# A change to a kernel

A Trainium2 kernel in raw Bass. Each change is traced through the code before it is run; then its result is given, and at the end why.

## The inputs

From the reference program:

~~~python
kernel_name = 'mk_gnn_preln_d4_gnn_r64_570b59'
~~~

The reference program's inputs, by name, type and shape:

~~~text
x: float32 [100000, 64]
src: int32 [25000]
dst: int32 [25000]
edge_attr_32: float32 [25000, 32]
L0_gnn_W_msg_w: float32 [64, 160]
L0_gnn_W_msg_b: float32 [64]
L0_gnn_W_w: float32 [128, 160]
L0_gnn_W_b: float32 [128]
L0_gnn_a: float32 [128, 1]
L1_gnn_fc_w: float32 [64, 64]
L1_gnn_fc_b: float32 [64]
L2_gnn_W1: float32 [64, 64]
L2_gnn_b1: float32 [64]
L2_gnn_W2: float32 [64, 64]
L2_gnn_b2: float32 [64]
L3_gnn_W1: float32 [64, 64]
L3_gnn_b1: float32 [64]
L3_gnn_W2: float32 [64, 64]
L3_gnn_b2: float32 [64]
~~~

## The kernel

This version passes the check below. Parts that the changes do not touch are left out, as marked.

~~~python
from contextlib import ExitStack
from functools import partial
import concourse.bass as bass
from concourse import mybir
from concourse.alu_op_type import AluOpType as ALU
F32 = mybir.dt.float32
F16 = mybir.dt.float16
I32 = mybir.dt.int32
U8 = mybir.dt.uint8
ACT = mybir.ActivationFunctionType
AX = mybir.AxisListType
P = 128
# ... lines 13 to 20 left out
COLS = TILES * F
# ... lines 22 to 25 left out
W = GP * P
GT = 4
UR = 1024
NODE_UNITS = -(-N // UR)
# ... lines 30 to 40 left out
LOCALS = GROUPS
UNITS = LOCALS + NODE_UNITS
# ... lines 43 to 48 left out
INSIDE = "CEF"
TICKS = UNITS + 7
# ... lines 51 to 53 left out
def node_ticks(order):
    table, due, done = [], 0.0, 0
    for st, g in order:
        if g == GROUPS - 1:
            due += GAP[st]
        elif g < GROUPS - QUIET[st]:
# ... lines 60 to 64 left out
ORDER = [(st, g) for st in STAGES for g in range(GROUPS)]
TICKS_OF = node_ticks(ORDER)
AHEAD = [t for (st, g), ticks in zip(ORDER, TICKS_OF) for t in ticks if st in "BD" and LOCALS <= t < UNITS]
AHEAD = AHEAD[:len(AHEAD) // 2 * 2]
def own_norm(t):
    return LOCALS <= t < UNITS and t not in AHEAD
# ... lines 71 to 74 left out
def need(eng, sem, value, cap=None):
    if isinstance(value, int):
        if value <= 0:
            return
        if cap is not None:
            value = min(value, cap)
    eng.wait_ge(sem, value)
def sems(nc, ctx, prefix, names):
# ... lines 83 to 85 left out
    for name, _, ring in (n.partition(":") for n in names.split()):
        if ring == "n":
            out[name] = made(name, (1, 2, 3))
        elif ring:
# ... lines 90 to 93 left out
def one(name, ctx, nc):
    sem = nc.alloc_semaphore(name)
# ... lines 96 to 109 left out
def build(nc, A, out):
    with ExitStack() as top:
        def sb(name, shape, dt=F32, ctx=top):
            return ctx.enter_context(nc.sbuf_tensor(name, shape, dt))
        def dram(name, shape, dt=F32):
            return nc.dram_tensor(name, shape, dt).ap()
        bank = [top.enter_context(nc.psum_tensor(f"bank{i}", [P, 512], F32)) for i in range(8)]
        C = dict(
            ident=sb("ident", [P, P]), center=sb("center", [P, P]), mean=sb("mean", [P, P]),
            eps=sb("eps", [P, 1]), wconv=sb("wconv", [P, 4, P]), bias=sb("bias", [P, 4]),
# ... lines 120 to 126 left out
        D = dict(
# ... lines 128 to 131 left out
            res=[dram(f"res{i}", (P, COLS)) for i in range(4)], h3=dram("h3_rows", (P, COLS)))
        D.update(rows=[a[0:P, :] for a in D["slots"]], local=[a[P:2 * P, :] for a in D["slots"]])
# ... lines 134 to 151 left out
def index_phase(K, outer):
    nc, A, C, D, bank = K["nc"], K["A"], K["C"], K["D"], K["bank"]
# ... lines 154 to 162 left out
    with Phase(nc) as ctx:
        def sb(name, shape, dt=F32):
            return ctx.enter_context(nc.sbuf_tensor(name, shape, dt))
# ... lines 166 to 192 left out
        s = sems(nc, ctx, "ix", "first cleared named loaded weights pool v pe act stored spread")
        mark = {}
        with nc.Block() as block:
# ... lines 196 to 198 left out
            def _(v):
# ... lines 200 to 212 left out
                link(v.memset(C["center"][:, :], 0.0))
# ... lines 214 to 216 left out
                for i in range(2):
                    link(v.memset(C["center"][i * F:i * F + F, i * F:i * F + F], -1.0 / F))
# ... lines 219 to 222 left out
                link(v.tensor_tensor(C["center"][:, :], C["center"][:, :], C["ident"][:, :], ALU.add))
# ... lines 224 to 277 left out
                v.wait_ge(s["weights"], NW * 16)
# ... lines 279 to 339 left out
            def _(sp):
                def load(dst_ap, src_ap, sem=s["weights"]):
# ... lines 342 to 373 left out
                for i, name in enumerate(bc):
                    for h in range(2):
                        if i < 4:
                            load(C["bias"][h * F:h * F + F, i:i + 1], A[name].rearrange("(f o) -> f o", o=1))
# ... lines 378 to 402 left out
            def _(pe):
# ... lines 404 to 430 left out
                pe.wait_ge(s["weights"], NW * 16)
# ... lines 432 to 456 left out
def fetch_node_rows(eng, A, C, H, i, at=None):
# ... lines 458 to 465 left out
def front_phase(K, H):
    nc, A, C, D, bank = K["nc"], K["A"], K["C"], K["D"], K["bank"]
    n, un = GROUPS, len(AHEAD) // 2
    R, RH, XR = 4, 16, XRING
    with Phase(nc) as ctx:
        ctx.phase_sems.extend(H["held"])
        def sb(name, shape, dt=F32):
            return ctx.enter_context(nc.sbuf_tensor(f"fr_{name}", shape, dt))
# ... lines 474 to 482 left out
        x2 = sb("x2", [P, 2, W])
# ... lines 484 to 487 left out
        s = sems(nc, ctx, "fr", "zeroed hot far hot_d counted tabled logged rooted stored looked kx2:2 kxd:4 kh:2 x2 edges:2 "
# ... lines 489 to 512 left out
        with nc.Block() as block:
            @block.sync
            def _(sp):
# ... lines 516 to 544 left out
                def keep_rows(g):
                    k, w = g % XR, w_of(g)
                    sp.wait_ge(s["xd_in"][k], landed(g))
                    sp.dma_start(of_group(D["res"][0], g), xin[:, k, w:2 * w]).then_inc(s["kxd"][k], 16)
                def keep_h(g):
                    sp.wait_ge(s["hh"], g + 1)
                    sp.dma_start(of_group(D["local"][0], g), hh[:, g % 2, 0:w_of(g)]).then_inc(s["kh"][g % 2], 16)
                    sp.wait_ge(s["x2"], g + 1)
                    sp.dma_start(of_group(D["lx"], g), x2[:, g % 2, 0:w_of(g)]).then_inc(s["kx2"][g % 2], 16)
# ... lines 554 to 593 left out
            def _(gp):
                for i in range(EARLY, 2 * TILES):
                    g = i // (4 * GP)
                    if i % (4 * GP) == 0 and g >= XR:
                        gp.wait_ge(s["x2"], g - XR + 1)
# ... lines 599 to 672 left out
            def _(act):
                act.preload_act_table_set("natural_log_exp_and_others")
                def hot_d(t):
# ... lines 676 to 678 left out
                    act.activation(d_far[:, t % 2, :], H["io"][:, 0:HI], ACT.Square, bias=H["dhi"][:, c]) \
# ... lines 680 to 683 left out
                    for a, weight in ((d_h1, H["w1"]), (d_h2, H["w2"])):
                        act.activation(a[:, k, :], d_far[:, t % 2, :], ACT.Relu, bias=weight[:, c], scale=-BEYOND) \
                            .then_inc(s["hot_d"], 1)
                def copies(g):
# ... lines 688 to 691 left out
                    act.activation(eT[0:EF, 0:w], bank[6][0:EF, 0:w], ACT.Copy).then_inc(s["e0T"], 1)
                    act.wait_ge(s["h1_t"], g + 1)
                    act.activation(h1T[:, 0:w], bank[4][:, 0:w], ACT.Copy).then_inc(s["h1T"], 1)
                    act.wait_ge(s["hd_t"], g + 1)
                    act.activation(hdT[:, 0:w], bank[4][:, 0:w], ACT.Copy).then_inc(s["hdT"], 1)
                def deviations(g):
# ... lines 698 to 703 left out
                    act.activation(lnv[:, 0:t], var[:, 0:t], ACT.Ln, bias=C["eps"][:, 0:1], scale=1.0 / F) \
# ... lines 705 to 710 left out
                def unit_deviations(g):
                    act.wait_ge(s["uvar"], g + 1)
                    act.activation(ulnv[:, :], uvar[:, :], ACT.Ln, bias=C["eps"][:, 0:1], scale=1.0 / F) \
# ... lines 714 to 716 left out
                def outputs(g):
# ... lines 718 to 721 left out
                    act.activation(logit[:, k, 0:w], bank[6][0:2, 0:w], ACT.Identity, bias=C["c0"][0:2, 0:1]) \
                        .then_inc(s["logit_out"], 1)
                    act.wait_ge(s["msg"], g + 1)
                    act.activation(of_group(C["keep"], g), bank[7][:, 0:w], ACT.Identity, bias=C["bmsg"][:, 0:1]) \
# ... lines 726 to 747 left out
            def _(v):
# ... lines 749 to 757 left out
                def center(g):
                    x = xin[:, g % XR, :]
                    v.wait_ge(s["xs_in"][g % XR], landed(g))
                    v.wait_ge(s["xd_in"][g % XR], landed(g))
                    v.tensor_reduce(mean[:, 0:2 * tiles(g)], rows3(x, g), AX.X, ALU.add).then_inc(s["mean"], 1)
                    v.wait_ge(s["mean"], g + 1)
                    v.scalar_tensor_tensor(rows3(cent, g), wide(mean, g), -1.0 / F, rows3(x, g), ALU.mult, ALU.add) \
                        .then_inc(s["cent"], 1)
# ... lines 766 to 774 left out
                def normalise(g):
                    k = g % 2
                    v.wait_ge(s["rstd"], g + 1)
                    if g >= 2:
                        v.wait_ge(s["h1_t"], g - 1)
                        v.wait_ge(s["hd_t"], g - 1)
                        v.wait_ge(s["kh"][k], g // 2 * 16)
                    v.tensor_copy(factor[:, 0:2 * tiles(g)], rstd[:, 0:2 * tiles(g)]).then_inc(s["factor"], 1)
                    v.wait_ge(s["factor"], g + 1)
                    v.scalar_tensor_tensor(rows3(hh[:, k, :], g), rows3(cent, g), 0.0, wide(factor, g), ALU.max, ALU.mult) \
                        .then_inc(s["hh"], 1)
                    v.wait_ge(s["hh"], g + 1)
                    if g >= 2:
                        v.wait_ge(s["kx2"][k], g // 2 * 16)
                    v.tensor_tensor(x2[:, k, 0:w_of(g)], xin[:, g % XR, 0:w_of(g)], hh[:, k, 0:w_of(g)], ALU.add) \
                        .then_inc(s["x2"], 1)
# ... lines 791 to 811 left out
                for t in range(n + 1):
                    for c in counts(t)[0]:
                        hot(c)
                    if t < n:
                        center(t)
# ... lines 817 to 826 left out
                    if t < n:
                        normalise(t)
# ... lines 829 to 836 left out
def softmax_phase(K):
    nc, C, D, bank = K["nc"], K["C"], K["D"], K["bank"]
    with Phase(nc) as ctx:
        def sb(name, shape, dt=F32):
            return ctx.enter_context(nc.sbuf_tensor(f"sm_{name}", shape, dt))
        logit = sb("logit", [P, 256])
        seam, gap, peak, ends, top = (sb(a, [P, 256]) for a in ("seam", "gap", "peak", "ends", "top"))
        weight, total, share = sb("weight", [P, 256]), sb("total", [P, 256]), sb("share", [P, 256])
# ... lines 845 to 851 left out
        with nc.Block() as block:
            @block.vector
            def _(v):
# ... lines 855 to 909 left out
                forward("sum", total, C["k_same"], weight, C["r_open"], C["k_prod"], (ALU.mult, ALU.add))
                backward("share", share, total)
# ... lines 912 to 915 left out
            def _(pe):
# ... lines 917 to 922 left out
                    pe.matmul(bank[to][0:KP, 0:1], a[0:1, at:at + KP], one_, start=True, stop=True) \
                        .then_inc(s["pe"], 1)
                for up, down, a, b in (("peak", "top", peak, top), ("sum", "share", total, share)):
                    row(up, a, 255)
                    column(up + " carry", carry, 0, 1)
                    column(up + " final", final, 0, 3)
                    row(down, b, 0)
                    column(down + " carry", back, 1, 1)
            @block.scalar
            def _(act):
                act.wait_ge(s["v"], mark["shifted"])
                act.activation(weight[0:KP, :], weight[0:KP, :], ACT.Exp).then_inc(s["act"], 1)
            @block.gpsimd
            def _(gp):
                for t in range(LOOK_FRONT, LOOK_FRONT + LOOK_SOFT):
                    gather_tile(gp, C["found"][:, t, :], D["table"], C["look"][:, t:t + 1]) \
                        .then_inc(s["looked"], 16)
            @block.sync
            def _(sp):
                for h in range(2):
                    sp.dma_start(C["same"][F * h:F * h + F, :], D["same"][h:h + 1, :].broadcast_to([F, HE])) \
                        .then_inc(s["stored"], 16)
                sp.wait_ge(s["v"], mark["att"])
                for h in range(2):
                    sp.dma_start(D["att"][h:h + 1, :].rearrange("o (c k) -> (o c) k", k=256),
                                 share[64 * h:64 * h + ROWS, :]).then_inc(s["stored"], 16)
                sp.wait_ge(s["stored"], 64)
                sp.wait_ge(s["looked"], 16 * LOOK_SOFT)
LOCAL_ROWS = (1, 3, 2, 4)
class Nodes:
# ... lines 953 to 959 stand in the diff
        self.y, self.x4, self.rows = sb("y", 1), sb("x4", 2), sb("rows", 4)
        self.square, self.std = sb("square", 3), sb("std", 2)
        self.mean, self.var, self.lnv, self.rstd = (sb(a, 1, 8) for a in ("mean", "var", "lnv", "rstd"))
        self.s = sems(K["nc"], ctx, "node", "loaded:3 turned x2 res x3 y x4 outT out_rows stored:4 centered:n "
                      "squared:n var:n std:n rstd:n h:n conv1:n act:n conv2:n local_t:4 local_rows:4 mean1 cent1 x2_rows")
    def rows_of(self, a, u):
        first = min((u - LOCALS) * UR, N - UR)
        return a[first:first + UR, :].rearrange("(p r) f -> p r f", r=UR // P)
    def loads(self, u):
        return 16 * (u // 3 + 1)
def node_sync(K, nd, sp):
    s, n, D = nd.s, UNITS, K["D"]
    def load(u):
        need(sp, s["turned"], u - 2)
        if u < LOCALS:
            w = pairs_of(u) * P
            sp.dma_start(nd.x_in[:, u % 3, 0:w], D["lx"][:, u * W:u * W + w]).then_inc(s["loaded"][u % 3], 16)
        elif u in AHEAD:
            at = AHEAD.index(u) * W
            sp.dma_start(nd.x_in[:, u % 3, :], D["nx"][:, at:at + W]).then_inc(s["loaded"][u % 3], 16)
        else:
            sp.dma_start(nd.x_in[:, u % 3, :].rearrange("p (r f) -> p r f", f=F), nd.rows_of(K["A"]["x"], u)) \
                .then_inc(s["loaded"][u % 3], 16)
    def keep_local(kind, u):
        w = pairs_of(u) * P
        sp.wait_ge(s["local_rows"][kind], u + 1)
        sp.dma_start(D["local"][LOCAL_ROWS[kind]][:, u * W:u * W + w], nd.rows[:, kind, 0:w]) \
            .then_inc(s["stored"][kind], 16)
    def write(u):
# ... lines 989 to 1007 left out
def node_tensor(K, nd, pe):
    s, n, C, bank = nd.s, UNITS, K["C"], K["bank"]
# ... lines 1010 to 1017 left out
    def center(i, src, ready, u):
        pe.wait_ge(ready, u + 1)
        need(pe, s["h"][i], u)
        pe.matmul(bank[i][:, :], C["center"][:, :], src, start=True, stop=True).then_inc(s["centered"][i], 1)
# ... lines 1022 to 1033 left out
    def first(t):
        if 0 <= t - 3 < n:
            need(pe, s["x3"], t - 3)
            conv1(2, t - 3)
        if 0 <= t - 2 < n:
            need(pe, s["std"][3], min(t - 4, n))
            need(pe, s["std"][2], t - 2)
            variance(2, t - 2)
        if local(t - 3):
            if local(t - 6):
                pe.wait_ge(s["local_rows"][3], t - 5)
            elif local(t - 4):
                pe.wait_ge(s["local_rows"][2], t - 3)
            else:
                pe.wait_ge(s["x2"], t - 1)
            turn(nd.h[2][:, (t - 3) % 2, :], s["local_t"][0])
    def second(t, between=None):
        if node(t - 6):
            if t - 2 < n:
                pe.wait_ge(s["x2"], t - 1)
# ... lines 1054 to 1057 left out
        if 0 <= t - 5 < n:
            if node(t - 6):
                pe.wait_ge(s["x4"], t - 5 - LOCALS)
            need(pe, s["act"][3], t - 5)
# ... lines 1062 to 1064 left out
        if 0 <= t - 4 < n:
            need(pe, s["std"][2], min(t - 1, n))
            need(pe, s["std"][3], t - 4)
# ... lines 1068 to 1070 left out
                pe.wait_ge(s["local_rows"][0], t - 2)
            else:
                pe.wait_ge(s["local_rows"][3], t - 5)
            turn(nd.h[3][:, (t - 5) % 2, :], s["local_t"][1])
        if 0 <= t - 3 < n:
            conv2(2, t - 3)
        if 0 <= t - 1 < n:
            u = t - 1
            if node(t - 6):
                pe.wait_ge(s["out_rows"], t - 5 - LOCALS)
            elif local(t - 5):
                pe.wait_ge(s["local_rows"][1], t - 4)
            elif local(t - 3):
                pe.wait_ge(s["local_rows"][0], t - 2)
            elif local(t - 6):
                pe.wait_ge(s["local_rows"][3], t - 5)
            elif t >= 2:
                pe.wait_ge(s["x2"], t - 1)
            if not own_norm(u):
                pe.wait_ge(s["loaded"][u % 3], nd.loads(u))
            else:
                pe.wait_ge(s["x2_rows"], norms_until(u) + 1)
            turn(nd.x_in[:, u % 3, :], s["turned"])
        if node(t - 5):
            conv2(3, t - 5)
    def third(t):
        if 0 <= t - 3 < n:
            center(3, nd.x3[:, (t - 3) % 3, :], s["x3"], t - 3)
        if local(t - 3):
# ... lines 1100 to 1106 stand in the diff
            else:
                pe.wait_ge(s["x2"], t)
            pe.wait_ge(s["act"][3], t - 4)
            turn(nd.act[3][:, 0, :], s["local_t"][3])
    return first, second, third
def node_scalar(K, nd, act):
    s, n, C, bank = nd.s, UNITS, K["C"], K["bank"]
    def local(u):
        return 0 <= u < LOCALS
    def log_var(i, u):
        act.wait_ge(s["var"][i], u + 1)
        need(act, s["h"][i], u)
        act.activation(nd.std[:, i - 2, :], bank[4][:, :], ACT.Ln, bias=C["eps"][:, 0:1]) \
            .then_inc(s["std"][i], 1)
    def deviation(i, u):
        act.wait_ge(s["std"][i], u + 1)
        act.activation(nd.std[:, i - 2, :], nd.std[:, i - 2, :], ACT.Exp, scale=-0.5).then_inc(s["rstd"][i], 1)
    def relu(i, u):
        act.wait_ge(s["conv1"][i], u + 1)
        if local(u - 1):
            act.wait_ge(s["local_t"][i], u)
        if u > 0 and i == 2:
            act.wait_ge(s["conv2"][2], u)
        elif u > LOCALS:
            act.wait_ge(s["conv2"][3], u - LOCALS)
        act.activation(nd.act[i][:, 0, :], bank[5 if i == 2 else 1][:, :], ACT.Relu, bias=C["bias"][:, 2 * i - 4:2 * i - 3]) \
            .then_inc(s["act"][i], 1)
    def squares(i, u):
        act.wait_ge(s["centered"][i], u + 1)
        need(act, s["var"][i], u)
# ... lines 1137 to 1140 left out
    def row_deviation(u):
        i = norms_until(u)
        act.wait_ge(s["var"][1], i + 1)
        act.activation(nd.lnv[:, 0, :], nd.var[:, 0, :], ACT.Ln, bias=C["eps"][:, 0:1], scale=1.0 / F) \
            .then_inc(s["std"][1], 1)
        act.wait_ge(s["std"][1], i + 1)
        act.activation(nd.rstd[:, 0, :], nd.lnv[:, 0, :], ACT.Exp, scale=-0.5).then_inc(s["rstd"][1], 1)
    def local_copy(kind, u):
        act.wait_ge(s["local_t"][kind], u + 1)
        need(act, s["stored"][kind], u * 16)
        act.activation(nd.rows[:, kind, :], bank[0][:, :], ACT.Copy).then_inc(s["local_rows"][kind], 1)
    def begin(t):
        if 0 <= t - 3 < n:
            relu(2, t - 3)
        if 0 <= t - 2 < n:
            log_var(2, t - 2)
    def rest(t, between=None):
        if local(t - 3):
            local_copy(0, t - 3)
        if 0 <= t - 2 < n:
            deviation(2, t - 2)
        if LOCALS <= t - 6 < n:
            i = t - 6 - LOCALS
            act.wait_ge(s["outT"], i + 1)
            act.wait_ge(s["stored"][i % 4], 16 * (LOCALS + i // 4))
            act.activation(nd.rows[:, i % 4, :], bank[0][:, :], ACT.Copy).then_inc(s["out_rows"], 1)
        if between:
            between()
        if 0 <= t - 5 < n:
            relu(3, t - 5)
        if 0 <= t - 4 < n:
            log_var(3, t - 4)
        if local(t - 5):
            local_copy(1, t - 5)
        if 0 <= t - 4 < n:
            deviation(3, t - 4)
        if own_norm(t):
            row_squares(t)
        if 0 <= t - 1 < n:
# ... lines 1180 to 1187 stand in the diff
            row_deviation(t)
        if local(t - 3):
            local_copy(2, t - 3)
        if 0 <= t - 1 < n:
            squares(2, t - 1)
        if local(t - 5):
            local_copy(3, t - 5)
    return begin, rest
def node_vector(K, nd, v):
    s, n, C, bank = nd.s, UNITS, K["C"], K["bank"]
    def rows3(a):
        return a.rearrange("p (t f) -> p t f", f=F)
    def wide(col):
        return col[:, 0, :].rearrange("p (t o) -> p t o", o=1).broadcast_to([P, 8, F])
    def normalise(i, u):
        v.wait_ge(s["rstd"][i], u + 1)
        h = nd.h[i][:, u % 2, :]
        need(v, s["conv1"][i], u - 1)
        if 0 <= u - 2 < LOCALS:
            v.wait_ge(s["local_t"][i - 2], u - 1)
        v.scalar_tensor_tensor(h, bank[i][:, :], 0.0, nd.std[:, i - 2, :], ALU.max, ALU.mult).then_inc(s["h"][i], 1)
        return h
    def head(t):
        if own_norm(t):
            i, x = norms_until(t), rows3(nd.x_in[:, t % 3, :])
            v.wait_ge(s["loaded"][t % 3], nd.loads(t))
            v.tensor_reduce(nd.mean[:, 0, :], x, AX.X, ALU.add).then_inc(s["mean1"], 1)
            v.wait_ge(s["mean1"], i + 1)
            v.scalar_tensor_tensor(rows3(nd.cent[:, 0, :]), wide(nd.mean), -1.0 / F, x, ALU.mult, ALU.add) \
# ... lines 1217 to 1233 stand in the diff
            v.wait_ge(s["squared"][1], norms_until(t) + 1)
            v.tensor_reduce(nd.var[:, 0, :], rows3(nd.square[:, 0, :]), AX.X, ALU.add).then_inc(s["var"][1], 1)
        if LOCALS <= t - 5 < n:
            u, i = t - 5, t - 5 - LOCALS
            v.wait_ge(s["conv2"][3], i + 1)
            v.wait_ge(s["h"][3], u + 1)
            v.scalar_tensor_tensor(bank[1][:, :], bank[1][:, :], C["bias"][:, 3:4], nd.h[3][:, u % 2, :],
                                   ALU.add, ALU.add).then_inc(s["y"], 1)
            v.wait_ge(s["y"], i + 1)
            v.wait_ge(s["x3"], u + 1)
            need(v, s["outT"], i - 1)
            v.scalar_tensor_tensor(nd.x4[:, u % 2, :], bank[1][:, :], 0.0, nd.x3[:, u % 3, :],
                                   ALU.max, ALU.add).then_inc(s["x4"], 1)
        if own_norm(t):
            i = norms_until(t)
            v.wait_ge(s["rstd"][1], i + 1)
            v.scalar_tensor_tensor(rows3(nd.h1[:, 0, :]), rows3(nd.cent[:, 0, :]), 0.0, wide(nd.rstd),
                                   ALU.max, ALU.mult).then_inc(s["h"][1], 1)
            v.wait_ge(s["h"][1], i + 1)
            v.tensor_tensor(nd.x_in[:, t % 3, :], nd.x_in[:, t % 3, :], nd.h1[:, 0, :], ALU.add) \
                .then_inc(s["x2_rows"], 1)
    return head, tail
def main_phase(K):
    nc, A, C, D, bank = K["nc"], K["A"], K["C"], K["D"], K["bank"]
    R = 4
    with Phase(nc) as ctx:
        def sb(name, r, shape=W):
            return ctx.enter_context(nc.sbuf_tensor(f"mn_{name}", [P, r, shape], F32))
        nd = Nodes(K, ctx)
        ring, aux, rin = sb("ring", R), sb("aux", 2), sb("rin", 3)
        scaled, fcol = sb("scaled", 1), sb("fcol", 2)
        kv = ctx.enter_context(nc.sbuf_tensor("mn_kv", [2, 2, W], F32))
        total, h = sb("total", 2), sb("h", 2)
        mixed, cent, part, square, x = sb("mixed", 1), sb("cent", 2), sb("part", 1), sb("square", 1), sb("x", 3)
        mean, var, lnv, rstd = (sb(a, r, 8) for a, r in (("mean", 1), ("var", 1), ("lnv", 1), ("rstd", 2)))
        tmp = sb("tmp", 1, 2)
        pad, scales, sums = sb("pad", 2, P), sb("scales", 1, 256), sb("sums", 1, 256)
        val, none, partn, hi = (sb(a, 1, TILES) for a in ("val", "none", "partn", "hi"))
        vi = ctx.enter_context(nc.sbuf_tensor("mn_vi", [P, TILES], I32))
        wi = ctx.enter_context(nc.sbuf_tensor("mn_wi", [P, TILES], I32))
        carry = ctx.enter_context(nc.sbuf_tensor("mn_carry", [1, P], F32))
        final = ctx.enter_context(nc.sbuf_tensor("mn_final", [1, P], F32))
        unit = ctx.enter_context(nc.sbuf_tensor("mn_unit", [1, 1], F32))
        keep = C["keep"]
        s = sems(nc, ctx, "mn", "kv_in:2 aux_in:2 res_in:3 x_kept:3 fetched:4 gs turned total joined fcol_in:2 scaled product "
                 "mixed back part x mean cent squared var lnv rstd h row res stored h_kept:2 sent looked looked_last late late_pe so_kept")
        def w_of(g):
            return pairs_of(g) * P
        def tiles(g):
            return 2 * pairs_of(g)
        def rows3(a, g):
            return a[:, 0:w_of(g)].rearrange("p (t f) -> p t f", f=F)
        def of_group(a, g):
            return a[:, g * W:g * W + w_of(g)]
        def group3(a, g):
            return of_group(a, g).rearrange("p (t f) -> p t f", f=F)
        def wide(col, g, at=0):
            return col[:, at:at + tiles(g)].rearrange("p (t o) -> p t o", o=1).broadcast_to([P, tiles(g), F])
        def scale(col, g):
            return wide(col, g, 2 * GP * g)
        def flat(a):
            return a.rearrange("p (t f) -> (p t) f", f=F)
        n = GROUPS
        order, ticks = ORDER, TICKS_OF
        late_looks = TILES - LOOK_FRONT - LOOK_SOFT
        mark = {}
        def at(st, g):
            return STAGES.index(st) * n + g
        def norm_at(st, g):
            return NORMS.index(st) * n + g
        def x_at(st, g):
            return "ABDF".index(st) * n + g
        def evicted(eng, st, g):
            if st in "CE":
                eng.wait_ge(s["row"], at(st, g) - n + 1)
            elif st == "B":
                eng.wait_ge(s["part"], g + 1)
            else:
                eng.wait_ge(s["x"], x_at(st, g) + 1)
        def gathers(i):
            return 16 * sum(tiles(j % n) for j in range(n, i + 1) if j % R == i % R)
        def fcol_uses(i):
            return sum(1 for j in range(i + 1) if j % 2 == i % 2 and order[j][0] != "B")
        def h_uses(i, k):
            return sum(1 for j in range(i) if j % 2 == k and order[j][0] in "AD")
        with nc.Block() as block:
            @block.vector
            def _(v):
                def gather_sum(st, g):
                    i = at(st, g)
                    k = i % R
                    w = w_of(g)
                    here = ring[:, k, 0:w]
# ... lines 1327 to 1338 left out
                def scan(st, g):
# ... lines 1340 to 1349 left out
                    if g > 0:
                        v.wait_ge(s["total"], i)
                    v.tensor_tensor_scan(total[:, i % 2, 0:w], of_group(C["same"], g), source,
                                         0.0 if g == 0 else total[:, 1 - i % 2, W - 1:W], ALU.mult, ALU.add) \
                        .then_inc(s["total"], 1)
                    if g == n - 1:
                        v.wait_ge(s["total"], i + 1)
                        end = total[:, i % 2, w - 1:w]
# ... lines 1358 to 1361 left out
                    if st in "CDEF":
                        v.wait_ge(s["total"], i + 1)
# ... lines 1364 to 1367 left out
                        v.tensor_tensor(scaled[:, 0, 0:w], total[:, i % 2, 0:w], fcol[:, i % 2, 0:w], ALU.mult) \
                            .then_inc(s["scaled"], 1)
                def center(st, g, xin):
                    i = norm_at(st, g)
                    v.tensor_reduce(mean[:, 0, 0:tiles(g)], xin, AX.X, ALU.add).then_inc(s["mean"], 1)
                    v.wait_ge(s["mean"], i + 1)
                    v.scalar_tensor_tensor(rows3(cent[:, i % 2, :], g), wide(mean[:, 0, :], g), -1.0 / F, xin,
                                           ALU.mult, ALU.add).then_inc(s["cent"], 1)
                def finish(st, g):
# ... lines 1377 to 1379 left out
                    if st in "CE":
# ... lines 1381 to 1383 left out
                    if st == "A":
# ... lines 1385 to 1390 left out
                        center(st, g, rows3(x[:, g % 3, :], g))
# ... lines 1392 to 1399 left out
                    if st in "BD":
# ... lines 1401 to 1404 left out
                        center(st, g, rows3(x[:, k, :], g))
# ... lines 1406 to 1417 left out
                def normalise(st, g):
                    i = norm_at(st, g)
                    w = w_of(g)
                    v.wait_ge(s["rstd"], i + 1)
                    if st == "D" or st == "A" and g >= 2:
                        v.wait_ge(s["h_kept"][at(st, g) % 2], 16 * h_uses(at(st, g), at(st, g) % 2))
                    hb = h[:, at(st, g) % 2, :]
                    v.scalar_tensor_tensor(rows3(hb, g), rows3(cent[:, i % 2, :], g), 0.0, wide(rstd[:, i % 2, :], g),
                                           ALU.max, ALU.mult).then_inc(s["h"], 1)
                    v.wait_ge(s["h"], i + 1)
                    if st in "BD":
                        v.tensor_tensor(group3(keep, g), rows3(hb, g), scale(C["f2m"], g), ALU.mult) \
                            .then_inc(s["row"], 1)
                    if st != "D":
                        v.tensor_tensor(x[:, i % 3, 0:w], x[:, i % 3, 0:w], hb[:, 0:w], ALU.add).then_inc(s["res"], 1)
# ... lines 1433 to 1487 left out
                for i, (st, g) in enumerate(order):
# ... lines 1489 to 1497 left out
                    if g < n - 1:
                        for t in ticks[i][:1]:
                            head(t)
                    if st in "BD" and g > 0:
                        normalise(st, g - 1)
                    if st == "A" and g > 1:
                        normalise(st, g - 2)
                    if g == n - 1:
                        if st == "A":
                            normalise(st, g - 1)
                        finish(st, g)
                        if st in NORMS:
                            variance(st, g)
                            normalise(st, g)
                        if st == "A":
                            late()
                    for t in ticks[i]:
                        if g == n - 1 or t > ticks[i][0]:
# ... lines 1516 to 1518 left out
            def _(sp):
                def fill_kv(st, g):
                    i = at(st, g)
                    if st != "B":
                        if i >= 2 * n + 2:
                            sp.wait_ge(s["scaled"], i - 2 * n - 1)
                        elif i >= 2:
# ... lines 1526 to 1537 left out
                def fill_late(st, g):
# ... lines 1539 to 1541 left out
                    if st in "ABDF":
# ... lines 1543 to 1552 left out
                        sp.dma_start(rin[:, r % 3, 0:w_of(g)], of_group(D["res"]["ABDF".index(st)], g)) \
                            .then_inc(s["res_in"][r % 3], 16)
                def store(st, g):
# ... lines 1556 to 1560 left out
                    elif st != "F":
# ... lines 1562 to 1564 left out
                    if st in NORMS:
# ... lines 1566 to 1568 left out
                        else:
                            sp.wait_ge(s["res"], r + 1)
                        sp.dma_start(of_group(D["res"][NORMS.index(st) + 1], g), x[:, r % 3, 0:w_of(g)]) \
# ... lines 1572 to 1576 left out
                fill_kv(*order[0])
                fill_kv(*order[1])
                fill_late(*order[0])
                load(0)
                load(1)
                for i, (st, g) in enumerate(order):
                    if g < n - 1:
                        for t in ticks[i]:
                            keep_local(t)
                    if st == "A" and g < n - 2:
                        fill_kv(*order[i + 2])
                    elif st != "A" and g < n - 1:
                        fill_kv(*order[i + 1])
                    if st == "A" and g > 1:
                        store(*order[i - 2])
                    if g > 0 and (st != "A" or g == n - 1):
                        store(*order[i - 1])
                    if i + 1 < len(order):
                        if order[i + 1] == ("F", 0):
                            sp.wait_ge(s["h_kept"][0], 16 * h_uses(4 * n, 0))
                            sp.wait_ge(s["h_kept"][1], 16 * h_uses(4 * n, 1))
                        fill_late(*order[i + 1])
                    if g < n - 1:
                        for t in ticks[i]:
                            tick(t)
                    if g == n - 1:
# ... lines 1603 to 1608 left out
                        if i + 1 < len(order):
                            fill_kv(*order[i + 1])
                        for t in ticks[i]:
# ... lines 1612 to 1615 left out
            def _(gp):
                bound_o = limit(gp, "out_limit", N)
                def fetch(st, g):
                    i = at(st, g)
                    k = i % R
                    if st == "B" and g == 0:
                        gp.wait_ge(s["late"], mark["addr"])
                        gp.wait_ge(s["h_kept"][0], 16 * h_uses(n, 0))
                        gp.wait_ge(s["h_kept"][1], 16 * h_uses(n, 1))
                    elif st == "B" and 2 * GP * (g + 1) > TILES - LOOK_LAST >= 2 * GP * g:
                        gp.wait_ge(s["late"], mark["all"])
                    elif g == 0:
                        gp.wait_ge(s["stored"], 16 * (i - n))
                        gp.wait_ge(nd.s["stored"][LOCAL_ROWS.index(STAGES.index(st) - 1)], 16 * LOCALS)
                    if i - R >= n:
                        gp.wait_ge(s["turned"], i - R - n + 1)
                    else:
                        gp.wait_ge(s["total"], i - R + 1)
                    for j in range(tiles(g)):
                        t = 2 * GP * g + j
                        gather_tile(gp, ring[:, k, j * F:j * F + F], flat(D["slots"][STAGES.index(st) - 1]),
                                    C["addr"][:, t:t + 1]).then_inc(s["fetched"][k], 16)
                def send(g):
                    gp.wait_ge(s["row"], at("F", g) - n + 1)
                    for j in range(tiles(g)):
                        t = 2 * GP * g + j
                        gp.indirect_dma_start(
                            out=K["out"], out_offset=bass.IndirectOffsetOnAxis(ap=C["scat"][:, t:t + 1], axis=0),
                            in_=keep[:, t * F:t * F + F], in_offset=None,
                            bounds_check=bound_o, oob_is_err=False).then_inc(s["sent"], 16)
                for j, t in enumerate(range(TILES - late_looks, TILES)):
                    if j % LOOK_PACE == 0 and j > 0:
                        gp.wait_ge(s["x"], j // LOOK_PACE)
                    gather_tile(gp, C["found"][:, t, :], D["table"], C["look"][:, t:t + 1]) \
# ... lines 1650 to 1659 stand in the diff
                               F=C["wconv"][:, 3, :])
                first, second, third = node_tensor(K, nd, pe)
                def turn_rows(i, g):
                    pe.wait_ge(s["gs"], i + 1)
                    if i > n:
                        pe.wait_ge(s["mixed"], i - n)
                    for j in range(pairs_of(g)):
                        c = slice(j * P, j * P + P)
                        last = pe.transpose(bank[6][:, c], ring[:, i % R, c], C["ident"][:, :])
                    last.then_inc(s["turned"], 1)
                def product(i, st, g):
                    w = w_of(g)
                    if st == "B":
                        pe.wait_ge(s["total"], i + 1)
                        if g == n - 1:
                            pe.wait_ge(s["joined"], 4)
                        pe.wait_ge(s["kv_in"][i % 2], 16 * ((i - n) // 2 + 1))
                        pe.matmul(bank[6][:, 0:w], weights[st], total[:, i % 2, 0:w], start=True, stop=False)
                        pe.matmul(bank[6][:, 0:w], C["brow"][:, :], kv[:, i % 2, 0:w], start=False, stop=True) \
                            .then_inc(s["product"], 1)
                        return
                    pe.wait_ge(s["scaled"], i - 2 * n + 1)
                    pe.matmul(bank[6][:, 0:w], weights[st], scaled[:, 0, 0:w], start=True, stop=True) \
                        .then_inc(s["product"], 1)
                def back(i, st, g):
                    if st == "A":
                        pe.wait_ge(s["total"], i + 1)
                        if g == n - 1:
                            pe.wait_ge(s["joined"], 2)
                        source = total[:, i % 2, :]
                    else:
                        pe.wait_ge(s["mixed"], i - n + 1)
                        source = mixed[:, 0, :]
                    if i >= 1:
                        evicted(pe, *order[i - 1])
                    for j in range(pairs_of(g)):
                        c = slice(j * P, j * P + P)
                        last = pe.transpose(bank[7][:, c], source[:, c], C["ident"][:, :])
                    last.then_inc(s["back"], 1)
                def late():
                    eye = C["ident"][0:KP, 0:KP]
                    pe.wait_ge(s["late"], mark["osc"])
                    for j in range(2):
                        last = pe.transpose(bank[6][:, j * P:j * P + P], pad[:, j, :], C["ident"][:, :])
                    last.then_inc(s["late_pe"], 1)
                    pe.wait_ge(s["late"], mark["scan"])
                    pe.matmul(bank[6][0:1, 256:256 + KP], sums[0:KP, 0, 255:256], eye, start=True, stop=True) \
                        .then_inc(s["late_pe"], 1)
                    pe.wait_ge(s["late"], mark["carry"])
                    pe.matmul(bank[6][0:KP, 384:385], carry[0:1, 0:KP], unit[0:1, 0:1], start=True, stop=True) \
                        .then_inc(s["late_pe"], 1)
                    pe.wait_ge(s["late"], mark["carried"])
                    pe.matmul(bank[6][0:KP, 0:1], final[0:1, 0:KP], unit[0:1, 0:1], start=True, stop=True) \
                        .then_inc(s["late_pe"], 1)
                    pe.wait_ge(s["late"], mark["so"])
                for i, (st, g) in enumerate(order):
                    if st in "CEF" or st in "BD" and (g == 0 or not ticks[i - 1]):
                        turn_rows(i, g)
                    if st != "A" and g > 0 and not (st in "BD" and ticks[i - 1]):
                        back(i - 1, st, g - 1)
                    if g < n - 1:
                        for t in ticks[i][:1]:
                            first(t)
                    inside = st in INSIDE and g < n - 1 and len(ticks[i]) > 0
# ... lines 1724 to 1729 left out
                    for t in ticks[i]:
                        if g == n - 1 or t > ticks[i][0]:
                            first(t)
                        second(t, partial(product, i, st, g) if inside and t == ticks[i][0] else None)
                        if st in "BD" and g < n - 1 and t == ticks[i][0]:
                            turn_rows(i + 1, g + 1)
                            back(i, st, g)
                        if st == "A" and g < n - 1 and t == ticks[i][0]:
                            back(i, st, g)
                        third(t)
                    if st == "A" and g < n - 1 and not ticks[i]:
                        back(i, st, g)
            @block.scalar
            def _(act):
                act.preload_act_table_set("natural_log_exp_and_others")
                begin, rest = node_scalar(K, nd, act)
                def squares(i, g):
                    act.wait_ge(s["cent"], i + 1)
                    act.activation(square[:, 0, 0:w_of(g)], cent[:, i % 2, 0:w_of(g)], ACT.Square) \
                        .then_inc(s["squared"], 1)
                def deviation(i, g):
                    act.wait_ge(s["var"], i + 1)
                    act.activation(lnv[:, 0, 0:tiles(g)], var[:, 0, 0:tiles(g)], ACT.Ln, bias=C["eps"][:, 0:1],
                                   scale=1.0 / F).then_inc(s["lnv"], 1)
                    act.wait_ge(s["lnv"], i + 1)
                    act.activation(rstd[:, i % 2, 0:tiles(g)], lnv[:, 0, 0:tiles(g)], ACT.Exp, scale=-0.5) \
                        .then_inc(s["rstd"], 1)
                def mix(i, st, g):
                    act.wait_ge(s["product"], i - n + 1)
                    w, layer = w_of(g), "CDEF".find(st)
                    if st == "B":
                        act.activation(mixed[:, 0, 0:w], bank[6][:, 0:w], ACT.Copy).then_inc(s["mixed"], 1)
                    else:
                        act.activation(mixed[:, 0, 0:w], bank[6][:, 0:w], ACT.Relu if st in "CE" else ACT.Identity,
                                       bias=C["bias"][:, layer:layer + 1]).then_inc(s["mixed"], 1)
                def own_rows(st, g):
                    i = at(st, g)
                    act.wait_ge(s["back"], i + 1)
                    act.wait_ge(s["gs"], i + 1)
                    for j in range(tiles(g)):
                        t = 2 * GP * g + j
                        last = act.activation(keep[:, t * F:t * F + F], bank[7][:, j * F:j * F + F], ACT.Copy,
                                              scale=C["f2m"][:, t:t + 1])
                    last.then_inc(s["row"], 1)
                for i, (st, g) in enumerate(order):
                    if st == "A" and g > 0:
                        squares(norm_at(st, g - 1), g - 1)
                    if st in "CE" and g > 0:
                        own_rows(st, g - 1)
                    if g < n - 1:
                        for t in ticks[i][:1]:
                            begin(t)
                    if st in "BD" and g > 0:
                        squares(norm_at(st, g - 1), g - 1)
                    inside = st in INSIDE and g < n - 1 and len(ticks[i]) > 0
                    if st in "BD" and not inside:
                        mix(i, st, g)
                    if st in NORMS and g > 0:
                        deviation(norm_at(st, g - 1), g - 1)
                    if st in "CEF" and not inside:
                        mix(i, st, g)
                    if st in "CE" and g == n - 1:
                        own_rows(st, g)
                    if st in NORMS and g == n - 1:
                        squares(norm_at(st, g), g)
                        deviation(norm_at(st, g), g)
                    for t in ticks[i]:
                        if g == n - 1 or t > ticks[i][0]:
                            begin(t)
                        rest(t, partial(mix, i, st, g) if inside and t == ticks[i][0] else None)
# ... lines 1800 to 1814 left out
    out = nc.dram_tensor("out_0_dram", (N, F), F32, kind="ExternalOutput").ap()
# ... lines 1816 to 1818 left out
~~~

## The check

Each version is built for the chip and then run in the instruction-level simulator with its race detector on. The run must end, and the outputs must be finite and agree with the reference within bounds. A version can fail by a data race, a semaphore race, a deadlock, NaN or inf, wrong values, a read of memory that it has not written, or a refusal by the build. The simulator fills memory that was never written with NaN and refuses most reads of bytes that still belong to an earlier tile.

## Change 1, to the kernel above

~~~diff
--- before.py
+++ after.py
@@ -953,7 +953,7 @@
     def __init__(self, K, ctx):
         def sb(name, r, shape=W):
             return ctx.enter_context(K["nc"].sbuf_tensor(f"node_{name}", [P, r, shape], F32))
-        self.x_in, self.x2, self.x3 = sb("x_in", 3), sb("x2", 3), sb("x3", 3)
+        self.x_in, self.x2, self.res, self.x3 = sb("x_in", 3), sb("x2", 2), sb("res", 2), sb("x3", 3)
         self.h1, self.cent = sb("h1", 1), sb("cent", 1)
         self.h = {2: sb("h2", 2), 3: sb("h3", 2)}
         self.act = {2: sb("act2", 1), 3: sb("act3", 1)}
@@ -1100,7 +1100,7 @@
             pe.wait_ge(s["x2"], t)
             turn(nd.act[2][:, 0, :], s["local_t"][2])
         if 0 <= t - 1 < n:
-            center(2, nd.x2[:, (t - 1) % 3, :], s["x2"], t - 1)
+            center(2, nd.x2[:, (t - 1) % 2, :], s["x2"], t - 1)
         if local(t - 5):
             if local(t - 3):
                 pe.wait_ge(s["local_rows"][2], t - 2)
@@ -1180,8 +1180,8 @@
             u = t - 1
             act.wait_ge(s["turned"], u + 1)
             need(act, s["centered"][2], u - 1)
-            need(act, s["x3"], u - 2)
-            act.activation(nd.x2[:, u % 3, :], bank[0][:, :], ACT.Copy).then_inc(s["x2"], 1)
+            need(act, s["res"], u - 1)
+            act.activation(nd.x2[:, u % 2, :], bank[0][:, :], ACT.Copy).then_inc(s["x2"], 1)
         if 0 <= t - 3 < n:
             squares(3, t - 3)
         if own_norm(t):
@@ -1217,17 +1217,18 @@
                 .then_inc(s["cent1"], 1)
     def tail(t):
         if 0 <= t - 2 < n:
-            normalise(2, t - 2)
+            u = t - 2
+            h = normalise(2, u)
+            v.wait_ge(s["h"][2], u + 1)
+            v.wait_ge(s["x2"], u + 1)
+            v.tensor_tensor(nd.res[:, u % 2, :], nd.x2[:, u % 2, :], h, ALU.add).then_inc(s["res"], 1)
         if 0 <= t - 3 < n:
             u = t - 3
             v.wait_ge(s["conv2"][2], u + 1)
-            v.wait_ge(s["h"][2], u + 1)
-            v.scalar_tensor_tensor(bank[5][:, :], bank[5][:, :], C["bias"][:, 1:2], nd.h[2][:, u % 2, :],
-                                   ALU.add, ALU.add).then_inc(s["res"], 1)
             v.wait_ge(s["res"], u + 1)
-            v.wait_ge(s["x2"], u + 1)
             need(v, s["centered"][3], u - 2)
-            v.tensor_tensor(nd.x3[:, u % 3, :], bank[5][:, :], nd.x2[:, u % 3, :], ALU.add).then_inc(s["x3"], 1)
+            v.scalar_tensor_tensor(nd.x3[:, u % 3, :], bank[5][:, :], C["bias"][:, 1:2], nd.res[:, u % 2, :],
+                                   ALU.add, ALU.add).then_inc(s["x3"], 1)
         if 0 <= t - 4 < n:
             normalise(3, t - 4)
         if own_norm(t):
@@ -1650,10 +1651,10 @@
                         .then_inc(s["looked"] if t < TILES - LOOK_LAST else s["looked_last"], 16)
                 for st, g in order[n:]:
                     fetch(st, g)
+                for g in range(n):
+                    send(g)
                 for k in range(4):
                     gp.wait_ge(nd.s["stored"][k], 16 * (LOCALS + (NODE_UNITS - k + 3) // 4))
-                for g in range(n):
-                    send(g)
             @block.tensor
             def _(pe):
                 weights = dict(B=C["fc"][:, :], C=C["wconv"][:, 0, :], D=C["wconv"][:, 1, :], E=C["wconv"][:, 2, :],
~~~

### Trace

1. The hunks in order.
 - `Nodes.__init__`: `x2` shrinks from 3 slots to 2, and a new SBUF tensor `res` gets 2 slots of W fp32.
 - `third`: `center(2, …)` reads `x2[(t - 1) % 2]`.
 - `rest`: the copy from bank 0 writes `x2[u % 2]`, and its wait on `x3` (u - 2) becomes a wait on `res` (u - 1).
 - `tail`: `res = x2 + h` is computed at t - 2, and `x3` becomes one `scalar_tensor_tensor` over bank 5, a bias column and `res`. The old in-place write of bank 5 goes.
 - gpsimd in `main_phase`: the `send(g)` loop moves ahead of the four waits on `nd.s["stored"][k]`.

2. Names, shapes and space. `res` is already in the `Nodes` semaphore list ("turned x2 res x3"), and it is now incremented once per unit at one place in `tail`, as before. W columns fill a bank, since `std` of W columns takes `bank[4][:, :]`, so W is 512 and one slot is 2 KiB. The growth is 2 - 1 = 1 slot, 2 KiB per partition. The full total cannot be formed from the printed lines, and the growth is small.

3. Is the 2-slot `x2` overwritten too early? At u = 2 the copy writes slot 0, last holding unit 0. `need(act, s["centered"][2], 1)` says that PE's center of unit 0 is complete, and `need(act, s["res"], 1)` says that the vector's read of unit 0 is complete. At u = 10 the values are 9 and 9, so unit 8 is finished with by both readers. At u = UNITS - 1 the same holds with u - 1. The old later reader, `x3`, no longer reads `x2`. Both printed readers are covered by those two waits.

4. Could those waits form a cycle? In `rest(t)`, u = t - 1, so the wait asks for `res` ≥ t - 2, which is unit t - 3, computed in `tail(t - 1)`. In `tail(t)`, u = t - 2 needs `x2` ≥ t - 1, which is the copy made in `rest(t - 1)`. At t = 2 the first `res` needs `x2` ≥ 1, supplied by `rest(1)`, whose own needs are 0 - 1 and are skipped. Its `rstd` for unit t - 2 comes from `deviation(2, t - 2)` earlier in `rest(t)`, before the `x2` copy of that tick. Each wait points to an earlier tick or an earlier place, so no cycle appears.

5. Slots of `res`. `tail(t)` writes unit t - 2 and then reads unit t - 3 for `x3`; these are opposite parities. Writing unit u reuses the slot of unit u - 2, read by `x3` in `tail(t - 1)`. Between them stands `v.wait_ge(s["h"][2], u + 1)`, met by the completion of `normalise(2, u)`, which follows that read on the same vector queue. The Trainium skill's PSUM page calls the ScalarE/VectorE/GpSimdE queues strict FIFO, so the old read is over. The read itself follows `v.wait_ge(s["res"], u + 1)`, so its bytes are written and landed.

6. The removed block held `h[2]` ≥ u + 1 and `x2` ≥ u + 1. Both now stand before the `res` add, with u the same unit, and `x3` waits for `res`. Slot `h[2][u % 2]` is next written by `normalise(2, u + 2)`. Its old vector reader, the `res` add of unit u, lies before the `x3` of unit u, and `res` ≥ u + 1 has been waited for there in `tail(u + 3)`; `normalise(2, u + 2)` comes in `tail(u + 4)`. Its printed wait on conv1 covers the matmul reader, and the `local_t` wait covers the transpose.

7. Bank 5. The new `x3` reads bank 5 after `conv2[2]` ≥ u + 1. PE's next write is guarded by `need(pe, s["x3"], t - 3)` before `conv1(2, t - 3)`: for unit u, `x3` ≥ u means unit u - 1 has been read. The operands are one PSUM tensor, one SBUF tensor and a [P, 1] scalar, which keeps to the limit of one PSUM tensor input for VectorE.

8. Slots of `x3` still have `need(v, s["centered"][3], u - 2)`. The other reader, `x4` at t - 5, is earlier on the vector: at unit u + 3 the write comes in `tail(u + 6)`, while `x4` of u comes in the head/tail part of tick u + 5. The wait for `conv2[2]` ≥ u + 4 stands between them, and PE raises that count in tick u + 6, after its own wait for `x4` of unit u. The `conv2` and `centered` waits are unchanged by the diff.

9. Now the move of `send`. `send(g)` waits only for `s["row"]` ≥ `at("F", g) - n + 1` and then issues an indirect DMA into `K["out"]`. The old code first waited for `nd.s["stored"][k]` ≥ `16 * (LOCALS + (NODE_UNITS - k + 3) // 4)`, k = 0..3. What do those counts cover? LOCALS come from `keep_local`; the rest are the node units' stores, one per unit into `stored[i % 4]`, fed by `nd.rows[:, i % 4, :]` from `outT`. The body of `write(u)` is left out; `out_rows` and the unit count NODE_UNITS = ceil(N / 1024), with `rows_of` covering all N rows, point to dense stores over the rows of `out`.

10. Does another line order those stores before `send`? `row` is raised by `finish` and `normalise` on the vector and by `own_rows`; F's chain runs through `fetch`, `total`, `scaled`, `product`. `fetch` waits for `nd.s["stored"][…]` ≥ `16 * LOCALS` only, which counts no node store. ACT's `act.wait_ge(s["stored"][i % 4], 16 * (LOCALS + i // 4))` for unit i needs i // 4 earlier stores of that slot, so it never covers the last store of any of the four slots. The last four node stores are thus waited for nowhere printed before `send(0)`; the gpsimd waits now stand after all the sends.

11. Could queue order do it? The stores are on the sync queue and the sends on the gpsimd queue. The Trainium skill's DMA page says nothing orders DMAs across the 16 engines except the completion semaphore. Furthermore `send(0)` waits only for group 0 of F, while ticks of node units can still run at later groups of F (`for t in ticks[i]`), so the node stores may even be issued later.

12. Are the two row sets disjoint? `rows_of` walks every row up to N, with the last unit pulled back to N - UR, while the scatter takes any index up to the bound N. A scattered row lies inside some dense unit, and the scatter is meant to replace it. Rows of the last four units are 4 × 1024 rows, so hits there are to be expected, and a late dense store would also leave the wrong row.

13. Weighing. The `x2`/`res` rewrite closes: its riskiest access, the reuse of `x2[u % 2]`, is closed by `need(act, s["res"], u - 1)` together with `centered[2]`. The moved loop leaves two writes to `out` in DRAM with nothing between them. The detector should report it on any schedule; wrong values would follow only on some. What remains uncertain is the unseen body of `write`. The forecast is a data race on the output.

Verdict before the run: it fails with a data race (chance of passing: 7 in 100).

### Result

The version failed with a data race.

~~~text
RaceCondition: Single-core race (core 0)
WRITE(out_0_dram) without proper synchronization with prior op WRITE(out_0_dram) that updates node_stored3 to 784, but this WRITE only waited on node_stored3 >= 768 since its last clear or decrement (101 increments before that are not counted). Both are SDMA packets (numbered per (queue, engine) ring, over the whole run, in the order their producers registered them): prior is packets on HWDGE queue of SP (qSPDynamicHW) engines 0,1,2,3,4,5,6,7,8,9,10,11,12,13,14,15 (#1219 on engine 0); current is packet #1575 on SWDGE queue 0 (qPoolDynamic) engine 8: different DMA queues, and nothing but a wait [cut]
Prior Instruction I-15310 :  SP DMACopy wait:S[node_out_rows]>=96 out=[dt.float32@out_0_dram_set+6225920:[[512, 128], [1, 512]]] in=[dt.float32@node_rows_set+1536:[[2048, 128], [1, 512]]] queue=qSPDynamicHW mode=Copy oob_is_err=True cce_op=AluOpType.bypass single_packet=False ant_dge_precooked=True  update:S[node_stored3]+=16
Current Instruction I-18958 :  PL DMACopy out=[dt.float32@out_0_dram_set:[[64, 100000], [1, 64]]] in=[dt.float32@keep_set+448:[[12544, 128], [1, 64]], dt.int32@scat_i_set+7:[[196, 128], [1, 1]], R[Pool_out_limit]] queue=qPoolDynamic mode=Copy oob_is_err=False cce_op=AluOpType.bypass single_packet=False ant_dge_precooked=False  update:S[mn_sent]+=16
~~~

## Trying a fix

Step 10 found this. `node_stored3` 784 is 16 * (25 + 24), the store of node unit 95; ACT's wait for that unit reaches only 768. The scatter of tile 7 (`keep` offset 448) precedes gpsimd's wait for 784. The four final waits must stand before the `send` loop.

~~~diff
--- before.py
+++ after.py
@@ -1652,8 +1652,8 @@
                 for st, g in order[n:]:
                     fetch(st, g)
+                for k in range(4):
+                    gp.wait_ge(nd.s["stored"][k], 16 * (LOCALS + (NODE_UNITS - k + 3) // 4))
                 for g in range(n):
                     send(g)
-                for k in range(4):
-                    gp.wait_ge(nd.s["stored"][k], 16 * (LOCALS + (NODE_UNITS - k + 3) // 4))
             @block.tensor
             def _(pe):
~~~

For the 98 node units the waits ask for 25, 25, 24 and 24 stores per slot beyond the 25 local ones, so every dense store of `out` has landed before the first scatter. This order passed in the first kernel, and no store waits for a send, so no cycle arises. The `x2`/`res` rewrite stays; the remaining risk is a second fault there, perhaps against a left-out wait on `res`, which the first report hid. Chance of passing: 91 in 100.

The patched version passed the check.

The run confirms that the four waits ahead of the `send` loop are enough, and that the `x2`/`res` rewrite passes with them; it was not run on a chip. The patch cures the fault. It gives up the moved loop, so no scatter may overlap the last node stores. The forecast's "no store waits for a send" guesses in part at the left-out body of `write`. The printed code shows no second place to mend.

## Why change 1 failed

The rule, from the Trainium skill's DMA page, is that DMAs on different queues are not ordered by themselves, and that a wait for the full completion count orders them. A ring-reuse wait stops one store short of the slot's total. Before the change, the four gpsimd waits stood ahead of every `send` and closed that gap. On a chip, a dense store landing late would overwrite a scattered row it shares (not run).

The trace in hindsight. The forecast was right, with the true cause. Steps 9 and 10, with the separate queues of step 11, decided it; step 10 named the ACT wait that falls one store short. Step 11 is false in "`send(0)` waits only for group 0 of F": all fetches precede it on the queue, and the last waits for `turned` of group 20 of F. Step 12 is false in "4 × 1024 rows": units 94 to 97 cover 96256 to 99999, 3744 rows, since the last starts at 98976. Step 13's "nothing between them" holds for the reported pair: the credited count covers only the slot's stores before unit 95's. Steps 9 and 10 rested on the left-out `write` and `finish`; the prior instruction confirms the store. Step 12's expected hits are a guess. The `x2`/`res` rewrite stands unchanged in the patched version, which passed.

To carry over. When a loop of DMA writes moves ahead of completion waits, compare each semaphore's full count with what other waits already reach: a ring-reuse wait leaves the last store of each slot unordered.
